# Layer-one batch-1 statistics: fewer tiles measured up front, more measured beside phase 0, and the startup load and measure order rearranged

A Trainium2 kernel in raw Bass, reviewed for correctness before it was run.

## The reference

~~~python
import numpy as np
import jax
import jax.numpy as jnp
def _softmax(x, axis=-1):
    return jax.nn.softmax(x, axis=axis)
def _gelu(x):
    return jax.nn.gelu(x, approximate=True)
def _silu(x):
    return jax.nn.silu(x)
def _sigmoid(x):
    return jax.nn.sigmoid(x)
def _layernorm(x, axis=-1, eps=1e-5):
    m = jnp.mean(x, axis=axis, keepdims=True)
    v = jnp.var(x, axis=axis, keepdims=True)
    return (x - m) / jnp.sqrt(v + eps)
def _scatter_add(tgt, idx, src, axis=0):
    return tgt.at[idx].add(src)
def _segment_sum(src, seg, n):
    return jax.ops.segment_sum(src, seg, n)
kernel_name = 'mk_conv_preact_d2_conv_nhwc384_e450c2'
def setup_inputs(seed: int = 0):
    np.random.seed(seed)
    _w = jnp.asarray
    def _rec_inputs():
        import jax
        import jax.numpy as jnp
        _gk = jax.random.key(seed)
        x = 0.0001064 + 1 * jax.random.normal(jax.random.fold_in(_gk, 1), (2, 256, 256, 384), jnp.float32)
        return x
    x = _rec_inputs()
    def _L0_conv_setup():
        import jax, jax.numpy as jnp
        import numpy as np
        WINDOW = (1, 5, 20)
        FILL = 1.0
        def box_sum(x, axis, w):
            if w == 1:
                return x
            lo = w // 2
            hi = w - lo - 1
            xm = jnp.moveaxis(x, axis, -1)
            shp = xm.shape
            xr = xm.reshape(-1, 1, shp[-1])
            k = jnp.ones((1, 1, w), x.dtype)
            y = jax.lax.conv_general_dilated(xr, k, window_strides=(1,), padding=[(lo, hi)])
            return jnp.moveaxis(y.reshape(shp), -1, axis)
        key = jax.random.key(seed)
        x = jax.random.normal(key, (2, 256, 256, 384), dtype=jnp.float32)
        return {'x': x}
    _L0_conv_all = _L0_conv_setup()
    _L0_conv_in = {k: v for k, v in _L0_conv_all.items() if k in ()}
    del _L0_conv_all
    def _L1_conv_setup():
        import jax, jax.numpy as jnp
        import numpy as np
        WINDOW = (1, 5, 20)
        FILL = 1.0
        def box_sum(x, axis, w):
            if w == 1:
                return x
            lo = w // 2
            hi = w - lo - 1
            xm = jnp.moveaxis(x, axis, -1)
            shp = xm.shape
            xr = xm.reshape(-1, 1, shp[-1])
            k = jnp.ones((1, 1, w), x.dtype)
            y = jax.lax.conv_general_dilated(xr, k, window_strides=(1,), padding=[(lo, hi)])
            return jnp.moveaxis(y.reshape(shp), -1, axis)
        key = jax.random.key(seed)
        x = jax.random.normal(key, (2, 256, 256, 384), dtype=jnp.float32)
        return {'x': x}
    _L1_conv_all = _L1_conv_setup()
    _L1_conv_in = {k: v for k, v in _L1_conv_all.items() if k in ()}
    del _L1_conv_all
    return {
        "x": x,
    }
def reference(x):
    import jax
    import jax.numpy as jnp
    def _L0_conv_ref(x):
        import jax, jax.numpy as jnp
        import numpy as np
        WINDOW = (1, 5, 20)
        FILL = 1.0
        def box_sum(x, axis, w):
            if w == 1:
                return x
            lo = w // 2
            hi = w - lo - 1
            xm = jnp.moveaxis(x, axis, -1)
            shp = xm.shape
            xr = xm.reshape(-1, 1, shp[-1])
            k = jnp.ones((1, 1, w), x.dtype)
            y = jax.lax.conv_general_dilated(xr, k, window_strides=(1,), padding=[(lo, hi)])
            return jnp.moveaxis(y.reshape(shp), -1, axis)
        w0, w1, w2 = WINDOW
        s = box_sum(box_sum(x, 1, w0), 2, w1)
        num = box_sum(s * s, 3, w2)
        d = box_sum(box_sum(box_sum(x * x, 1, w0), 2, w1), 3, w2)
        c0 = box_sum(jnp.ones((x.shape[1],), x.dtype), 0, w0)
        c1 = box_sum(jnp.ones((x.shape[2],), x.dtype), 0, w1)
        norm = c0[:, None] * c1[None, :]
        denum = d * norm[None, :, :, None]
        return jnp.nan_to_num(num / denum, nan=FILL)
    def _L1_conv_ref(x):
        import jax, jax.numpy as jnp
        import numpy as np
        WINDOW = (1, 5, 20)
        FILL = 1.0
        def box_sum(x, axis, w):
            if w == 1:
                return x
            lo = w // 2
            hi = w - lo - 1
            xm = jnp.moveaxis(x, axis, -1)
            shp = xm.shape
            xr = xm.reshape(-1, 1, shp[-1])
            k = jnp.ones((1, 1, w), x.dtype)
            y = jax.lax.conv_general_dilated(xr, k, window_strides=(1,), padding=[(lo, hi)])
            return jnp.moveaxis(y.reshape(shp), -1, axis)
        w0, w1, w2 = WINDOW
        s = box_sum(box_sum(x, 1, w0), 2, w1)
        num = box_sum(s * s, 3, w2)
        d = box_sum(box_sum(box_sum(x * x, 1, w0), 2, w1), 3, w2)
        c0 = box_sum(jnp.ones((x.shape[1],), x.dtype), 0, w0)
        c1 = box_sum(jnp.ones((x.shape[2],), x.dtype), 0, w1)
        norm = c0[:, None] * c1[None, :]
        denum = d * norm[None, :, :, None]
        return jnp.nan_to_num(num / denum, nan=FILL)
    def _gn(v, G=32, eps=1e-5):
        B_, H_, W_, C_ = v.shape
        g = v.reshape(B_, H_, W_, G, C_ // G)
        m = jnp.mean(g, axis=(1, 2, 4), keepdims=True)
        s = jnp.var(g, axis=(1, 2, 4), keepdims=True)
        return ((g - m) / jnp.sqrt(s + eps)).reshape(v.shape)
    def _ln_c(v, eps=1e-6):
        m = jnp.mean(v, axis=-1, keepdims=True)
        s = jnp.var(v, axis=-1, keepdims=True)
        return (v - m) / jnp.sqrt(s + eps)
    def _ln_t(v, eps=1e-5):
        m = jnp.mean(v, axis=-1, keepdims=True)
        s = jnp.var(v, axis=-1, keepdims=True)
        return (v - m) / jnp.sqrt(s + eps)
    def _to_tokens(v):
        B_, H_, W_, C_ = v.shape
        return v.reshape(B_, H_ * W_, C_)
    def _from_tokens(t, like):
        return t.reshape(like.shape)
    x = x + _L0_conv_ref(_gn(x))
    x = x + _L1_conv_ref(_gn(x))
    return x
_drawn_inputs = setup_inputs
def setup_inputs(seed=0):
    import zlib
    import numpy as np
    out = dict(_drawn_inputs(seed))
    spreads = {}
    factors = {}
    for name, (base, spread) in spreads.items():
        noise = np.random.default_rng([zlib.crc32(name.encode()), seed]).standard_normal(out[name].shape)
        drawn = base * np.exp(spread * noise) if base else spread * noise
        out[name] = jnp.asarray(drawn.astype(out[name].dtype))
    for name, factor in factors.items():
        out[name] = (out[name] * factor).astype(out[name].dtype)
    return out
~~~

## The kernel before

This version passed the check below.

~~~python
from contextlib import ExitStack
import concourse.bass as bass
from concourse import mybir
from concourse.alu_op_type import AluOpType as ALU
F32 = mybir.dt.float32
ACT = mybir.ActivationFunctionType
P = 128
GROUPS = 32
EPS = 1e-5
W_BOX = 5
C_BOX = 20
C_LO = C_BOX // 2
C_HI = C_BOX - C_LO - 1
TILE_ROWS = 8
PAIRS = TILE_ROWS // 2
BODY = 2 * PAIRS
TINY = 2.0 ** -100
LN_SCALE = 2.0 ** 38
VAR_SCALE = 2.0 ** -40
LN2 = 0.6931471805599453
LN_TABLES = "natural_log_exp_and_others"
def similarity_layers_kernel(nc, x, out):
    B, H, W, C = x.shape
    HALVES = W // P
    KB = C // P
    CG = C // GROUPS
    SEGS = TILE_ROWS * HALVES
    PSEG = 2 * HALVES
    UNITS = 2 * KB
    TILES = H // TILE_ROWS
    NPAIR = H // 2
    LAYERS = 2
    PHASES = [(layer, b) for layer in range(LAYERS) for b in range(B)]
    NP_ = len(PHASES)
    assert W == 2 * P and C == 3 * P and TILES % 4 == 0 and B == 2 and TILES >= 8
    SPLIT = TILES // 2
    MID = SPLIT // 2
    UPFRONT = 4
    BESIDE = TILES - UPFRONT
    BESIDE_SPLIT = (SPLIT - UPFRONT) // 2
    BESIDE_END = BESIDE // 2
    REACH = W_BOX // 2
    WN = P + REACH
    HALF_COL = [0, P - REACH]
    c_span = [(max(0, P * k - C_HI), min(C, P * (k + 1) + C_LO)) for k in range(KB)]
    def tiles_of(t, b):
        return t[b].rearrange("h (j p) c -> p (h j) c", p=P)
    x1 = nc.dram_tensor("first_layer_out", x.shape, F32, kind="Internal").ap()
    source = [x, x1]
    target = [x1, out]
    with ExitStack() as ctx:
        def sb(name, shape, dt=F32):
            return ctx.enter_context(nc.sbuf_tensor(name, shape, dt))
        def sem(name):
            return ctx.enter_context(nc.semaphore(name))
        x_in = [sb(f"x_in{i}", [P, SEGS, C]) for i in range(2)]
        y_out = [sb(f"y_out{i}", [P, SEGS, C]) for i in range(2)]
        stat_tiles = [x_in[0], x_in[1], y_out[0], y_out[1]]
        centred = [sb(f"centred{i}", [P, PSEG, C]) for i in range(2)]
        square = [sb(f"square{i}", [P, PSEG, C]) for i in range(2)]
        sT = [sb(f"sT{i}", [P, KB, 2 * W]) for i in range(2)]
        tT = [sb(f"tT{i}", [P, KB, 2 * W]) for i in range(2)]
        recip = [sb(f"recip{i}", [P, PSEG, C]) for i in range(2)]
        newton = sb("newton", [P, PSEG, C])
        beside = sb("beside", [P, SEGS, C])
        out_stats = sb("out_stats", [P, GROUPS, SPLIT * 6])
        beside_stats = sb("beside_stats", [P, GROUPS, SPLIT * 6])
        lane_mv = [sb(f"lane_mv{b}", [P, 2, GROUPS, 2]) for b in range(B)]
        stat_tmp = sb("stat_tmp", [P, 5, GROUPS])
        stat_two = sb("stat_two", [P, 3, 2, GROUPS])
        rstd_row = sb("rstd_row", [P, C])
        mean_row = [sb(f"mean_row{i}", [P, C]) for i in range(2)]
        rstd_col = [sb(f"rstd_col{i}", [P, KB]) for i in range(NP_)]
        rvar_col = [sb(f"rvar_col{i}", [P, KB]) for i in range(NP_)]
        band_w = sb("band_w", [P, HALVES, WN])
        band_wc = sb("band_wc", [P, HALVES, WN])
        band_c = [sb(f"band_c{k}", [P, c_span[k][1] - c_span[k][0]]) for k in range(KB)]
        identity = sb("identity", [P, P])
        over_p = sb("over_p", [P, P])
        bias_ln = sb("bias_ln", [P, 1])
        bias_exp = sb("bias_exp", [P, 1])
        bias_var = sb("bias_var", [P, 1])
        bias_rstd = sb("bias_rstd", [P, 1])
        width_ps = [ctx.enter_context(nc.psum_tensor(f"width_ps{i}", [P, 2 * W], F32)) for i in range(3)]
        den_ps = [ctx.enter_context(nc.psum_tensor(f"den_ps{i}", [P, 512], F32)) for i in range(3)]
        num_ps = [ctx.enter_context(nc.psum_tensor(f"num_ps{i}", [P, 512], F32)) for i in range(2)]
        in_landed = [sem(f"in_landed{i}") for i in range(4)]
        out_landed = [sem(f"out_landed{i}") for i in range(2)]
        ones_set = sem("ones_set")
        bands_cut = sem("bands_cut")
        bands_ready = sem("bands_ready")
        constants_ready = sem("constants_ready")
        pool_chain = sem("pool_chain")
        beside_landed = sem("beside_landed")
        beside_done = sem("beside_done")
        tile_measured = sem("tile_measured")
        rows_centred = sem("rows_centred")
        rows_squared = sem("rows_squared")
        width_done = sem("width_done")
        width_taken = sem("width_taken")
        den_done = sem("den_done")
        num_done = sem("num_done")
        log_done = sem("log_done")
        recip_done = sem("recip_done")
        den_used = sem("den_used")
        num_used = sem("num_used")
        ratio_done = sem("ratio_done")
        rows_out = sem("rows_out")
        stats_done = sem("stats_done")
        dve_chain = sem("dve_chain")
        means_asked = sem("means_asked")
        means_given = sem("means_given")
        log_asked = sem("log_asked")
        log_given = sem("log_given")
        params_ready = sem("params_ready")
        def pairs_before(ph):
            return ph * NPAIR
        def in_phase(ph, p):
            return (ph + 1, p - NPAIR) if isinstance(p, int) and p >= NPAIR else (ph, p)
        def is_opening(ph, p, n):
            return ph == 0 and isinstance(p, int) and p < n
        def looped(eng, n, body, peeled, cuts=()):
            calls = {at: call for at, call in cuts}
            starts = sorted({0, n} | set(calls) | {p for p in peeled} | {p + 1 for p in peeled if p + 1 < n})
            for lo, hi in zip(starts, starts[1:]):
                if calls.get(lo) is not None:
                    calls[lo]()
                if lo in peeled:
                    body(lo, lo)
                elif hi > lo:
                    with eng.Fori(lo, hi) as i:
                        body(i, lo)
        def finish_pair(ph):
            return BESIDE_END * BODY if ph == 0 else BODY
        chunk = GROUPS // PAIRS
        with nc.Block() as block:
            @block.sync
            def _(sp):
                view = tiles_of(x, 0)
                def measure_loads(i, lo):
                    for s in range(4):
                        if lo > 0:
                            sp.wait_ge(tile_measured, i * 4 + s - 3)
                        sp.dma_start(stat_tiles[s][:], view[:, bass.ds((i * 4 + s) * SEGS, SEGS), :]
                                     ).then_inc(in_landed[s], 16)
                looped(sp, TILES // 4, measure_loads, [0])
                for s in range(UPFRONT):
                    sp.wait_ge(tile_measured, TILES + s - 3)
                    sp.dma_start(stat_tiles[s][:], tiles_of(x, 1)[:, s * SEGS:(s + 1) * SEGS, :]
                                 ).then_inc(in_landed[s], 16)
                for s in range(2):
                    sp.wait_ge(tile_measured, TILES + UPFRONT - 3 + s)
                    sp.dma_start(x_in[s][:], tiles_of(x, 0)[:, s * SEGS:(s + 1) * SEGS, :]
                                 ).then_inc(in_landed[s], 16)
                def load_beside(n):
                    sp.dma_start(beside[:], tiles_of(x, 1)[:, bass.ds((UPFRONT + n) * SEGS, SEGS), :]
                                 ).then_inc(beside_landed, 16)
                load_beside(0)
                sp.wait_ge(beside_done, 1)
                load_beside(1)
                for ph, (layer, b) in enumerate(PHASES):
                    src = tiles_of(source[layer], b)
                    dst = tiles_of(target[layer], b)
                    bodies = TILES // 2
                    def move_tiles(i, lo):
                        last = lo == bodies - 1
                        for s in range(2):
                            m = i * 2 + s
                            sp.wait_ge(rows_out, pairs_before(ph) + (m + 1) * PAIRS)
                            if not last:
                                sp.dma_start(x_in[s][:], src[:, bass.ds((m + 2) * SEGS, SEGS), :]
                                             ).then_inc(in_landed[s], 16)
                            elif ph + 1 < NP_:
                                nl, nb = PHASES[ph + 1]
                                if nl > 0:
                                    for o in range(2):
                                        sp.wait_ge(out_landed[o], 16 * (TILES // 2) * (nb + 1))
                                sp.dma_start(x_in[s][:], tiles_of(source[nl], nb)[:, s * SEGS:(s + 1) * SEGS, :]
                                             ).then_inc(in_landed[s], 16)
                            sp.dma_start(dst[:, bass.ds(m * SEGS, SEGS), :], y_out[s][:]
                                         ).then_inc(out_landed[s], 16)
                            if ph == 0 and lo < BESIDE_END - 1:
                                sp.wait_ge(beside_done, m + 2)
                                load_beside(m + 2)
                    looped(sp, bodies, move_tiles, [bodies - 1], [(BESIDE_END - 1, None)] if ph == 0 else [])
                for s in range(2):
                    sp.wait_ge(out_landed[s], 16 * (TILES // 2) * NP_)
            def loads_before(ph):
                return (TILES + UPFRONT) // 4 + ph * (TILES // 2)
            @block.gpsimd
            def _(pool):
                pool.wait_ge(ones_set, 1)
                cuts = 0
                for j in range(HALVES):
                    for band in (band_w, band_wc):
                        off = HALF_COL[j] - P * j
                        nc.gpsimd.affine_select(out=band[:, j, :], in_=band[:, j, :], compare_op=ALU.is_ge, fill=0.0,
                                                base=off + REACH, pattern=[[1, WN]], channel_multiplier=-1
                                                ).then_inc(pool_chain, 1)
                        cuts += 1
                        pool.wait_ge(pool_chain, cuts)
                        nc.gpsimd.affine_select(out=band[:, j, :], in_=band[:, j, :], compare_op=ALU.is_ge, fill=0.0,
                                                base=REACH - off, pattern=[[-1, WN]], channel_multiplier=1
                                                ).then_inc(bands_cut, 1)
                for k in range(KB):
                    lo, hi = c_span[k]
                    n = hi - lo
                    nc.gpsimd.affine_select(out=band_c[k][:], in_=band_c[k][:], compare_op=ALU.is_ge, fill=0.0,
                                            base=lo - P * k + C_HI, pattern=[[1, n]], channel_multiplier=-1
                                            ).then_inc(pool_chain, 1)
                    cuts += 1
                    pool.wait_ge(pool_chain, cuts)
                    nc.gpsimd.affine_select(out=band_c[k][:], in_=band_c[k][:], compare_op=ALU.is_ge, fill=0.0,
                                            base=P * k + C_LO - lo, pattern=[[-1, n]], channel_multiplier=1
                                            ).then_inc(bands_cut, 1)
                nc.gpsimd.affine_select(out=identity[:], in_=identity[:], compare_op=ALU.is_equal, fill=0.0, base=0,
                                        pattern=[[1, P]], channel_multiplier=-1).then_inc(bands_cut, 1)
                def centre(ph, p, i, e):
                    slot, g = e // PAIRS, e % PAIRS
                    if isinstance(p, int) and p == 0:
                        pool.wait_ge(params_ready, ph + 1)
                    if g == 0:
                        pool.wait_ge(in_landed[slot], (loads_before(ph) + i + 1) * 16)
                    if not (ph == 0 and isinstance(p, int) and p < 2):
                        pool.wait_ge(width_done, (ph * NPAIR + p - 1) * UNITS)
                    nc.gpsimd.tensor_tensor(centred[e % 2][:], x_in[slot][:, g * PSEG:(g + 1) * PSEG, :],
                                            mean_row[ph % 2][:].unsqueeze(1).to_broadcast([P, PSEG, C]),
                                            ALU.subtract).then_inc(rows_centred, 1)
                def add_ratio(ph, p, i, e):
                    slot, g = e // PAIRS, e % PAIRS
                    pool.wait_ge(ratio_done, ph * NPAIR + p + 1)
                    nc.gpsimd.tensor_tensor(y_out[slot][:, g * PSEG:(g + 1) * PSEG, :],
                                            x_in[slot][:, g * PSEG:(g + 1) * PSEG, :],
                                            y_out[slot][:, g * PSEG:(g + 1) * PSEG, :],
                                            ALU.subtract).then_inc(rows_out, 1)
                centre(0, 0, 0, 0)
                centre(0, 1, 0, 1)
                for ph in range(NP_):
                    def tiles(i, lo):
                        first, last = lo == 0, lo == NPAIR // BODY - 1
                        for e in range(BODY):
                            p = i * BODY + e
                            if last and e + 2 >= BODY:
                                if ph + 1 < NP_:
                                    centre(ph + 1, e + 2 - BODY, 0, e + 2 - BODY)
                            else:
                                centre(ph, p + 2, i + (e + 2) // BODY, (e + 2) % BODY)
                            if e > 0:
                                add_ratio(ph, p - 1, i, e - 1)
                            elif not first:
                                add_ratio(ph, p - 1, i - 1, BODY - 1)
                            elif ph > 0:
                                add_ratio(ph - 1, NPAIR - 1, TILES // 2 - 1, BODY - 1)
                    looped(pool, NPAIR // BODY, tiles, [0, NPAIR // BODY - 1])
                add_ratio(NP_ - 1, NPAIR - 1, TILES // 2 - 1, BODY - 1)
            @block.scalar
            def _(act):
                act.preload_act_table_set(LN_TABLES)
                act.wait_ge(constants_ready, 1)
                def finish_logs(ph):
                    n = ph + 1
                    act.wait_ge(log_asked, n)
                    nc.scalar.activation(stat_tmp[:, 3, :], stat_tmp[:, 2, :], ACT.Ln, bias=bias_var[:],
                                         scale=VAR_SCALE).then_inc(log_given, 1)
                    act.wait_ge(log_given, 2 * n - 1)
                    nc.scalar.activation(stat_tmp[:, 4, :], stat_tmp[:, 3, :], ACT.Exp, bias=bias_rstd[:],
                                         scale=-0.5).then_inc(log_given, 1)
                def squares(ph, p, par, half):
                    if half == 0:
                        act.wait_ge(rows_centred, ph * NPAIR + p + 1)
                        if not is_opening(ph, p, 2):
                            act.wait_ge(width_done, (ph * NPAIR + p - 1) * UNITS)
                    h = slice(half * 2, half * 2 + 2)
                    nc.scalar.activation(square[par][:, h, :], centred[par][:, h, :], ACT.Square
                                         ).then_inc(rows_squared, 1)
                def take(ph, p, par, k, is_t):
                    u = 2 * k + is_t
                    if u == 0:
                        if isinstance(p, int) and p == 0:
                            act.wait_ge(params_ready, ph + 1)
                        if not is_opening(ph, p, 2):
                            act.wait_ge(num_done, (ph * NPAIR + p - 1) * PSEG)
                    act.wait_ge(width_done, (ph * NPAIR + p) * UNITS + u + 1)
                    src = width_ps[u % 3][:]
                    if is_t:
                        nc.scalar.activation(tT[par][:, k, :], src, ACT.Copy, scale=rvar_col[ph][:, k:k + 1]
                                             ).then_inc(width_taken, 1)
                    else:
                        nc.scalar.activation(sT[par][:, k, :], src, ACT.Square, scale=rstd_col[ph][:, k:k + 1]
                                             ).then_inc(width_taken, 1)
                def invert(ph, p, par, i):
                    base = ph * NPAIR
                    if i == 0 and not is_opening(ph, p, 2):
                        act.wait_ge(ratio_done, base + p - 1)
                    act.wait_ge(den_done, (base + p) * PSEG + i + 1)
                    nc.scalar.activation(recip[par][:, i, :], den_ps[i % 3][:, 0:C], ACT.Ln, bias=bias_ln[:],
                                         scale=LN_SCALE).then_inc(log_done, 1)
                    act.wait_ge(log_done, (base + p) * PSEG + i + 1)
                    nc.scalar.activation(recip[par][:, i, :], recip[par][:, i, :], ACT.Exp, bias=bias_exp[:],
                                         scale=-1.0).then_inc(recip_done, 1)
                def step(ph, p, par):
                    (ph1, p1), (ph2, p2) = in_phase(ph, p + 1), in_phase(ph, p + 2)
                    for what in ("S0", "L0", "T0", "L1", "S1", "Q0", "T1", "L2", "Q1", "S2", "T2", "L3"):
                        n = int(what[1])
                        if what[0] == "L":
                            invert(ph, p, par, n)
                        elif what[0] == "Q":
                            if ph2 < NP_:
                                squares(ph2, p2, par, n)
                        elif ph1 < NP_:
                            take(ph1, p1, 1 - par, n, int(what[0] == "T"))
                finish_logs(0)
                for p in range(2):
                    for half in range(2):
                        squares(0, p, p, half)
                for k in range(KB):
                    take(0, 0, 0, k, 0)
                    take(0, 0, 0, k, 1)
                for ph in range(NP_):
                    def pairs(i, lo):
                        step(ph, i * 2, 0)
                        step(ph, i * 2 + 1, 1)
                    looped(act, NPAIR // 2, pairs, [0, NPAIR // 2 - 1],
                           [(finish_pair(ph) // 2, lambda: finish_logs(ph + 1))] if ph + 1 < NP_ else [])
            @block.tensor
            def _(pe):
                pe.wait_ge(bands_ready, 1)
                pe.wait_ge(constants_ready, 1)
                def finish_sums(ph):
                    n = 3 * ph
                    pe.wait_ge(means_asked, n + 1)
                    for half in range(2):
                        last = nc.tensor.matmul(num_ps[0][:, 0:GROUPS], over_p[:], stat_two[:, 0, half, :],
                                                start=(half == 0), stop=(half == 1))
                    last.then_inc(means_given, 1)
                    pe.wait_ge(means_asked, n + 2)
                    for half in range(2):
                        last = nc.tensor.matmul(num_ps[1][:, 0:GROUPS], over_p[:], stat_two[:, 2, half, :],
                                                start=(half == 0), stop=(half == 1))
                    last.then_inc(means_given, 1)
                    pe.wait_ge(means_asked, n + 3)
                    for k in range(KB):
                        last = nc.tensor.transpose(den_ps[0][:, P * k:P * (k + 1)], rstd_row[:, P * k:P * (k + 1)],
                                                   identity[:])
                    last.then_inc(means_given, 1)
                    pe.wait_ge(params_ready, ph + 1)
                def width_unit(ph, p, par, k, is_t):
                    u = 2 * k + is_t
                    if u == 0:
                        pe.wait_ge(rows_centred, ph * NPAIR + p + 1)
                    if u == 1:
                        pe.wait_ge(rows_squared, (ph * NPAIR + p + 1) * 2)
                    if not (is_opening(ph, p, 1) and u < 3):
                        pe.wait_ge(width_taken, (ph * NPAIR + p) * UNITS + u - 2)
                    data = square[par] if is_t else centred[par]
                    band = band_wc if is_t else band_w
                    bank = width_ps[u % 3]
                    for r in range(2):
                        for j in range(HALVES):
                            at = r * W + HALF_COL[j]
                            last = nc.tensor.matmul(bank[:, at:at + WN], data[:, r * 2 + j, P * k:P * (k + 1)],
                                                    band[:, j, :], start=(r == 0 and j == 0),
                                                    stop=(r == 1 and j == 1), skip_group_check=True)
                    last.then_inc(width_done, 1)
                def channel_unit(ph, p, par, i, is_num):
                    seg = (ph * NPAIR + p) * PSEG + i
                    if i == 0 and not is_num:
                        pe.wait_ge(width_taken, (ph * NPAIR + p + 1) * UNITS)
                    if is_num:
                        bank, data = num_ps[i % 2], sT[par]
                        if not (is_opening(ph, p, 1) and i < 2):
                            pe.wait_ge(num_used, seg - 1)
                    else:
                        bank, data = den_ps[i % 3], tT[par]
                        if not (is_opening(ph, p, 1) and i < 3):
                            pe.wait_ge(den_used, seg if i == 0 else seg - 2 if i == 3 else seg - 3)
                    at = (i // 2) * W + (i % 2) * P
                    for k in range(KB):
                        lo, hi = c_span[k]
                        last = nc.tensor.matmul(bank[:, lo:hi], data[:, k, at:at + P], band_c[k][:],
                                                start=(k == 0), stop=(k == KB - 1), skip_group_check=True)
                    last.then_inc(num_done if is_num else den_done, 1)
                def step(ph, p, par):
                    ph1, p1 = in_phase(ph, p + 1)
                    for what in ("S0", "D0", "T0", "D1", "S1", "N0", "T1", "D2", "S2", "N1", "T2", "D3", "N2", "N3"):
                        n = int(what[1])
                        if what[0] in "DN":
                            channel_unit(ph, p, par, n, what[0] == "N")
                        elif ph1 < NP_:
                            width_unit(ph1, p1, 1 - par, n, int(what[0] == "T"))
                finish_sums(0)
                for k in range(KB):
                    width_unit(0, 0, 0, k, 0)
                    width_unit(0, 0, 0, k, 1)
                for ph in range(NP_):
                    def pairs(i, lo):
                        step(ph, i * 2, 0)
                        step(ph, i * 2 + 1, 1)
                    looped(pe, NPAIR // 2, pairs, [0, NPAIR // 2 - 1],
                           [(finish_pair(ph) // 2, lambda: finish_sums(ph + 1))] if ph + 1 < NP_ else [])
            @block.vector
            def _(dve):
                links = [0]
                def link(instruction):
                    links[0] += 1
                    instruction.then_inc(dve_chain, 1)
                    dve.wait_ge(dve_chain, links[0])
                for j in range(HALVES):
                    nc.vector.memset(band_w[:, j, :], 1.0)
                    nc.vector.memset(band_wc[:, j, :], float(W_BOX))
                for k in range(KB):
                    nc.vector.memset(band_c[k][:], 1.0)
                nc.vector.memset(identity[:], 1.0).then_inc(ones_set, 1)
                nc.vector.memset(over_p[:], 0.5 / P)
                nc.vector.memset(bias_ln[:], TINY * LN_SCALE)
                nc.vector.memset(bias_exp[:], LN2 * 38)
                nc.vector.memset(bias_var[:], EPS * VAR_SCALE)
                nc.vector.memset(bias_rstd[:], -LN2 * 20).then_inc(constants_ready, 1)
                def measure(tile, groups, stats, column):
                    for g in groups:
                        last = nc.vector.bn_stats(stats[:, g, bass.ds(column * 6, 6)],
                                                  tile[:, :, CG * g:CG * (g + 1)])
                    return last
                def lane_totals(b, half, groups, stats):
                    for g in groups:
                        last = nc.vector.bn_aggr(lane_mv[b][:, half, g, :], stats[:, g, :])
                    link(last)
                for half in range(2):
                    with dve.Fori(0, SPLIT // 4) as i:
                        for s in range(4):
                            dve.wait_ge(in_landed[s], (half * (SPLIT // 4) + i + 1) * 16)
                            measure(stat_tiles[s], range(GROUPS), out_stats, i * 4 + s).then_inc(tile_measured, 1)
                    dve.wait_ge(tile_measured, (half + 1) * SPLIT)
                    lane_totals(0, half, range(GROUPS), out_stats)
                for s in range(UPFRONT):
                    dve.wait_ge(in_landed[s], (TILES // 4 + 1) * 16)
                    measure(stat_tiles[s], range(GROUPS), beside_stats, s).then_inc(tile_measured, 1)
                dve.wait_ge(bands_cut, 2 * HALVES + KB + 1)
                for d in range(REACH):
                    for j, col in ((0, d), (1, WN - 1 - d)):
                        last = nc.vector.tensor_scalar(band_wc[:, j, col:col + 1], band_w[:, j, col:col + 1],
                                                       float(REACH + 1 + d), None, ALU.mult)
                last.then_inc(bands_ready, 1)
                def finish(ph):
                    b = PHASES[ph][1]
                    asked, logs = 3 * ph, ph + 1
                    mean_l, var_l = lane_mv[b][:, :, :, 0], lane_mv[b][:, :, :, 1]
                    nc.vector.tensor_copy(stat_two[:, 0, :, :], mean_l).then_inc(means_asked, 1)
                    dve.wait_ge(means_given, asked + 1)
                    mean = num_ps[0][:, 0:GROUPS]
                    link(nc.vector.tensor_tensor(stat_two[:, 1, :, :], mean_l,
                                                 mean.unsqueeze(1).to_broadcast([P, 2, GROUPS]), ALU.subtract))
                    link(nc.vector.tensor_tensor(stat_two[:, 1, :, :], stat_two[:, 1, :, :], stat_two[:, 1, :, :],
                                                 ALU.mult))
                    nc.vector.tensor_tensor(stat_two[:, 2, :, :], stat_two[:, 1, :, :], var_l, ALU.add
                                            ).then_inc(means_asked, 1)
                    nc.vector.tensor_copy(mean_row[ph % 2][:].rearrange("p (g c) -> p g c", c=CG),
                                          mean.unsqueeze(2).to_broadcast([P, GROUPS, CG]))
                    dve.wait_ge(means_given, asked + 2)
                    nc.vector.tensor_copy(stat_tmp[:, 2, :], num_ps[1][:, 0:GROUPS]).then_inc(log_asked, 1)
                    dve.wait_ge(log_asked, logs)
                    link(nc.vector.tensor_scalar(stat_tmp[:, 0, :], stat_tmp[:, 2, :], EPS, None, ALU.add))
                    dve.wait_ge(log_given, 2 * logs)
                    link(nc.vector.tensor_tensor(stat_tmp[:, 1, :], stat_tmp[:, 4, :], stat_tmp[:, 4, :], ALU.mult))
                    link(nc.vector.tensor_tensor(stat_tmp[:, 1, :], stat_tmp[:, 1, :], stat_tmp[:, 0, :], ALU.mult))
                    link(nc.vector.tensor_scalar(stat_tmp[:, 1, :], stat_tmp[:, 1, :], -0.5, 1.5, ALU.mult, ALU.add))
                    link(nc.vector.tensor_tensor(stat_tmp[:, 1, :], stat_tmp[:, 1, :], stat_tmp[:, 4, :], ALU.mult))
                    nc.vector.tensor_copy(rstd_row[:].rearrange("p (g c) -> p g c", c=CG),
                                          stat_tmp[:, 1, :].unsqueeze(2).to_broadcast([P, GROUPS, CG])
                                          ).then_inc(means_asked, 1)
                    dve.wait_ge(means_given, asked + 3)
                    link(nc.vector.tensor_copy(rstd_col[ph][:], den_ps[0][:, 0:C].rearrange(
                        "p (k n) -> p k n", n=P)[:, :, 0]))
                    nc.vector.tensor_tensor(rvar_col[ph][:], rstd_col[ph][:], rstd_col[ph][:], ALU.mult
                                            ).then_inc(params_ready, 1)
                    dve.wait_ge(params_ready, ph + 1)
                def approach(ph, p, par, i):
                    dve.wait_ge(recip_done, (ph * NPAIR + p) * PSEG + i + 1)
                    if i == 0 and not is_opening(ph, p, 1):
                        dve.wait_ge(ratio_done, ph * NPAIR + p)
                    nc.vector.scalar_tensor_tensor(newton[:, i, :], den_ps[i % 3][:, 0:C], TINY,
                                                   recip[par][:, i, :], ALU.add, ALU.mult).then_inc(den_used, 1)
                def weigh(ph, p, par, i):
                    dve.wait_ge(num_done, (ph * NPAIR + p) * PSEG + i + 1)
                    nc.vector.scalar_tensor_tensor(recip[par][:, i, :], num_ps[i % 2][:, 0:C], TINY,
                                                   recip[par][:, i, :], ALU.add, ALU.mult).then_inc(num_used, 1)
                def divide(ph, i, p, e):
                    slot, g = e // PAIRS, e % PAIRS
                    dve.wait_ge(num_used, (ph * NPAIR + p + 1) * PSEG)
                    dve.wait_ge(den_used, (ph * NPAIR + p + 1) * PSEG)
                    if g == 0 and not is_opening(ph, p, BODY):
                        dve.wait_ge(out_landed[slot], (ph * (TILES // 2) + i) * 16)
                    nc.vector.scalar_tensor_tensor(y_out[slot][:, g * PSEG:(g + 1) * PSEG, :], newton[:], 2.0,
                                                   recip[e % 2][:], ALU.subtract, ALU.mult).then_inc(ratio_done, 1)
                def measure_output(ph, i, lo, e):
                    q, early = e % PAIRS, e < PAIRS
                    quarter = range(q * chunk, (q + 1) * chunk)
                    layer, b = PHASES[ph]
                    if lo == 0 and early:
                        if not 0 < ph <= B:
                            return
                        tile, column, ends = ph * TILES - 1, TILES - SPLIT - 1, (PHASES[ph - 1][1], 1)
                    elif layer > 0:
                        return
                    else:
                        m = i * 2 + (-1 if early else 0)
                        tile = ph * TILES + m
                        column = m - SPLIT if lo > MID or (lo == MID and not early) else m
                        ends = (b, 0) if lo == MID and early else None
                    if q == 0:
                        dve.wait_ge(rows_out, (tile + 1) * PAIRS)
                    measure(y_out[1 if early else 0], quarter, out_stats, column).then_inc(stats_done, 1)
                    if ends:
                        dve.wait_ge(stats_done, tile * PAIRS + q + 1)
                        lane_totals(*ends, quarter, out_stats)
                def measure_beside(ph, i, lo, e):
                    q = e % PAIRS
                    if ph > 0 or lo >= BESIDE_END or q == 3:
                        return
                    third = range(GROUPS * q // 3, GROUPS * (q + 1) // 3)
                    n = i * 2 + e // PAIRS
                    if lo == BESIDE_SPLIT and e < PAIRS:
                        if q == 0:
                            dve.wait_ge(beside_done, n)
                        lane_totals(1, 0, third, beside_stats)
                    if q == 0:
                        dve.wait_ge(beside_landed, (n + 1) * 16)
                    column = n + UPFRONT - (SPLIT if lo >= BESIDE_SPLIT else 0)
                    last = measure(beside, third, beside_stats, column)
                    if q == 2:
                        last.then_inc(beside_done, 1)
                def finish_next(ph):
                    if ph == 0:
                        dve.wait_ge(beside_done, BESIDE)
                        lane_totals(1, 1, range(GROUPS), beside_stats)
                    finish(ph + 1)
                finish(0)
                for ph in range(NP_):
                    def tiles(i, lo):
                        for e in range(BODY):
                            p, par = i * BODY + e, e % 2
                            approach(ph, p, par, 0)
                            approach(ph, p, par, 1)
                            weigh(ph, p, par, 0)
                            measure_beside(ph, i, lo, e)
                            approach(ph, p, par, 2)
                            weigh(ph, p, par, 1)
                            approach(ph, p, par, 3)
                            weigh(ph, p, par, 2)
                            weigh(ph, p, par, 3)
                            divide(ph, i, p, e)
                            measure_output(ph, i, lo, e)
                    peeled = [0] + [MID] * (PHASES[ph][0] == 0) + [BESIDE_SPLIT] * (ph == 0)
                    looped(dve, NPAIR // BODY, tiles, peeled,
                           [(finish_pair(ph) // BODY, lambda: finish_next(ph))] if ph + 1 < NP_ else [])
def kernel(x):
    import numpy as np
    import concourse.bacc as bacc
    from concourse.bass_utils import run_bass_kernel_spmd
    nc = bacc.Bacc("TRN2", target_bir_lowering=False, num_devices=1, dynamic_dma_scratch_size=1024)
    a = np.ascontiguousarray(x)
    xin = nc.dram_tensor("in_x_dram", a.shape, mybir.dt.from_np(a.dtype), kind="ExternalInput").ap()
    out = nc.dram_tensor("out_0_dram", a.shape, mybir.dt.from_np(a.dtype), kind="ExternalOutput").ap()
    similarity_layers_kernel(nc, xin, out)
    r = run_bass_kernel_spmd(nc, [{"in_x_dram": a}], core_ids=[0])
    return r.results[0]["out_0_dram"]
~~~

## The change

The change shortens the startup before phase 0. Only two tiles of image 1 are measured up front, from the two `y_out` buffers. The first working tiles of image 0 are loaded ahead of them, and `finish(0)` runs before those two tiles are measured, so the other engines can start sooner. The remaining 30 tiles go through `beside` during phase 0, and `beside_done` now counts thirds of a tile. The closing `bn_aggr` for image 1 is spread over the last beside tile instead of standing in front of `finish(1)`.

~~~diff
--- before.py
+++ after.py
@@ -34,9 +34,9 @@
     NP_ = len(PHASES)
     assert W == 2 * P and C == 3 * P and TILES % 4 == 0 and B == 2 and TILES >= 8
     SPLIT = TILES // 2
     MID = SPLIT // 2
-    UPFRONT = 4
+    UPFRONT = 2
     BESIDE = TILES - UPFRONT
     BESIDE_SPLIT = (SPLIT - UPFRONT) // 2
     BESIDE_END = BESIDE // 2
     REACH = W_BOX // 2
@@ -143,21 +143,21 @@
                             sp.wait_ge(tile_measured, i * 4 + s - 3)
                         sp.dma_start(stat_tiles[s][:], view[:, bass.ds((i * 4 + s) * SEGS, SEGS), :]
                                      ).then_inc(in_landed[s], 16)
                 looped(sp, TILES // 4, measure_loads, [0])
-                for s in range(UPFRONT):
-                    sp.wait_ge(tile_measured, TILES + s - 3)
-                    sp.dma_start(stat_tiles[s][:], tiles_of(x, 1)[:, s * SEGS:(s + 1) * SEGS, :]
-                                 ).then_inc(in_landed[s], 16)
                 for s in range(2):
-                    sp.wait_ge(tile_measured, TILES + UPFRONT - 3 + s)
+                    sp.wait_ge(tile_measured, TILES - 3 + s)
                     sp.dma_start(x_in[s][:], tiles_of(x, 0)[:, s * SEGS:(s + 1) * SEGS, :]
                                  ).then_inc(in_landed[s], 16)
+                for s in range(UPFRONT):
+                    sp.wait_ge(tile_measured, TILES - 1 + s)
+                    sp.dma_start(stat_tiles[2 + s][:], tiles_of(x, 1)[:, s * SEGS:(s + 1) * SEGS, :]
+                                 ).then_inc(in_landed[2 + s], 16)
                 def load_beside(n):
                     sp.dma_start(beside[:], tiles_of(x, 1)[:, bass.ds((UPFRONT + n) * SEGS, SEGS), :]
                                  ).then_inc(beside_landed, 16)
                 load_beside(0)
-                sp.wait_ge(beside_done, 1)
+                sp.wait_ge(beside_done, 3)
                 load_beside(1)
                 for ph, (layer, b) in enumerate(PHASES):
                     src = tiles_of(source[layer], b)
                     dst = tiles_of(target[layer], b)
@@ -179,15 +179,15 @@
                                              ).then_inc(in_landed[s], 16)
                             sp.dma_start(dst[:, bass.ds(m * SEGS, SEGS), :], y_out[s][:]
                                          ).then_inc(out_landed[s], 16)
                             if ph == 0 and lo < BESIDE_END - 1:
-                                sp.wait_ge(beside_done, m + 2)
+                                sp.wait_ge(beside_done, (m + 2) * 3)
                                 load_beside(m + 2)
                     looped(sp, bodies, move_tiles, [bodies - 1], [(BESIDE_END - 1, None)] if ph == 0 else [])
                 for s in range(2):
                     sp.wait_ge(out_landed[s], 16 * (TILES // 2) * NP_)
             def loads_before(ph):
-                return (TILES + UPFRONT) // 4 + ph * (TILES // 2)
+                return TILES // 4 + ph * (TILES // 2)
             @block.gpsimd
             def _(pool):
                 pool.wait_ge(ones_set, 1)
                 cuts = 0
@@ -431,11 +431,8 @@
                             dve.wait_ge(in_landed[s], (half * (SPLIT // 4) + i + 1) * 16)
                             measure(stat_tiles[s], range(GROUPS), out_stats, i * 4 + s).then_inc(tile_measured, 1)
                     dve.wait_ge(tile_measured, (half + 1) * SPLIT)
                     lane_totals(0, half, range(GROUPS), out_stats)
-                for s in range(UPFRONT):
-                    dve.wait_ge(in_landed[s], (TILES // 4 + 1) * 16)
-                    measure(stat_tiles[s], range(GROUPS), beside_stats, s).then_inc(tile_measured, 1)
                 dve.wait_ge(bands_cut, 2 * HALVES + KB + 1)
                 for d in range(REACH):
                     for j, col in ((0, d), (1, WN - 1 - d)):
                         last = nc.vector.tensor_scalar(band_wc[:, j, col:col + 1], band_w[:, j, col:col + 1],
@@ -514,28 +511,30 @@
                         dve.wait_ge(stats_done, tile * PAIRS + q + 1)
                         lane_totals(*ends, quarter, out_stats)
                 def measure_beside(ph, i, lo, e):
                     q = e % PAIRS
-                    if ph > 0 or lo >= BESIDE_END or q == 3:
+                    if ph > 0 or lo >= BESIDE_END:
                         return
-                    third = range(GROUPS * q // 3, GROUPS * (q + 1) // 3)
                     n = i * 2 + e // PAIRS
-                    if lo == BESIDE_SPLIT and e < PAIRS:
+                    third = [range(GROUPS * t // 3, GROUPS * (t + 1) // 3) for t in range(3)]
+                    if lo == BESIDE_SPLIT and e < PAIRS and q < 3:
                         if q == 0:
-                            dve.wait_ge(beside_done, n)
-                        lane_totals(1, 0, third, beside_stats)
+                            dve.wait_ge(beside_done, n * 3)
+                        lane_totals(1, 0, third[q], beside_stats)
+                    if lo == BESIDE_END - 1 and e >= PAIRS and q > 0:
+                        dve.wait_ge(beside_done, n * 3 + q)
+                        lane_totals(1, 1, third[q - 1], beside_stats)
+                    if q == 3:
+                        return
                     if q == 0:
                         dve.wait_ge(beside_landed, (n + 1) * 16)
                     column = n + UPFRONT - (SPLIT if lo >= BESIDE_SPLIT else 0)
-                    last = measure(beside, third, beside_stats, column)
-                    if q == 2:
-                        last.then_inc(beside_done, 1)
-                def finish_next(ph):
-                    if ph == 0:
-                        dve.wait_ge(beside_done, BESIDE)
-                        lane_totals(1, 1, range(GROUPS), beside_stats)
-                    finish(ph + 1)
+                    measure(beside, third[q], beside_stats, column).then_inc(beside_done, 1)
                 finish(0)
+                for s in range(UPFRONT):
+                    dve.wait_ge(in_landed[2 + s], (TILES // 4 + 1) * 16)
+                    measure(stat_tiles[2 + s], range(GROUPS), beside_stats, s).then_inc(tile_measured, 1)
+                dve.wait_ge(tile_measured, TILES + UPFRONT)
                 for ph in range(NP_):
                     def tiles(i, lo):
                         for e in range(BODY):
                             p, par = i * BODY + e, e % 2
@@ -549,11 +548,11 @@
                             weigh(ph, p, par, 2)
                             weigh(ph, p, par, 3)
                             divide(ph, i, p, e)
                             measure_output(ph, i, lo, e)
-                    peeled = [0] + [MID] * (PHASES[ph][0] == 0) + [BESIDE_SPLIT] * (ph == 0)
+                    peeled = [0] + [MID] * (PHASES[ph][0] == 0) + [BESIDE_SPLIT, BESIDE_END - 1] * (ph == 0)
                     looped(dve, NPAIR // BODY, tiles, peeled,
-                           [(finish_pair(ph) // BODY, lambda: finish_next(ph))] if ph + 1 < NP_ else [])
+                           [(finish_pair(ph) // BODY, lambda: finish(ph + 1))] if ph + 1 < NP_ else [])
 def kernel(x):
     import numpy as np
     import concourse.bacc as bacc
     from concourse.bass_utils import run_bass_kernel_spmd
~~~

## The check

The check is the build for the chip, then a run in the instruction-level simulator with its race detector on. The run must end, and the outputs must be finite and agree with the reference within bounds. The ways it can end:

A. it passes
B. a data race: two accesses to the same memory (SBUF, PSUM or DRAM) that nothing orders, a PSUM bank conflict among them
C. a semaphore race: a wait that different increments can meet, or an increment or clear that is not ordered with a wait and can change what the wait sees
D. deadlock or hang: instructions wait on each other for ever, whether the build finds the cycle, the simulator stops, or the run times out
E. NaN or inf turns up in an output or on the way
F. wrong values: finite, but they differ from the reference by more than the check allows
G. a read of memory that was never written or still holds another tile's data, or an access out of bounds
H. the build refuses the kernel: no space, an operand or instruction that the hardware rules do not allow, or a check of the builder such as low-precision accumulation
I. the chip stops the program with an error

## The review, before the run

The numbers are TILES 32, SPLIT 16, UPFRONT 2, BESIDE 30, BESIDE_SPLIT 7, BESIDE_END 15, NPAIR 128 and BODY 8.

**Startup slots.** `x_in[s]` is reloaded after `tile_measured >= TILES - 3 + s`, which is 29 or 30. That means tiles 28 and 29, the last users of slots 0 and 1, are measured. `stat_tiles[2 + s]` waits for 31 or 32, so tiles 30 and 31 are measured. All four waits match the slot owners and rise in queue order.

**`in_landed`.** Every slot gets 8 increments of 16 in the measuring pass. Slots 0 and 1 then get the first x tile, and slots 2 and 3 get the upfront tiles, so each reaches 144. DVE waits for `(TILES // 4 + 1) * 16` = 144 on slots 2 and 3. Pool waits for `(loads_before(0) + 0 + 1) * 16` = 144 on slots 0 and 1. `loads_before(1)` = 24, which is 8 + 16 loads per slot, so later phases also line up.

**`y_out` reuse.** The upfront tiles now sit in `y_out` just before `divide` writes it. `dve.wait_ge(tile_measured, TILES + UPFRONT)` = 34 stands before the main loop, and 32 + 2 increments exist. It also orders columns 0 and 1 of `beside_stats` before the later `bn_aggr`.

**`finish(0)` moved earlier.** It needs PE (`means_given`) and ACT (`log_given`), which depend on `bands_ready` and `constants_ready`, both raised earlier by DVE. It needs nothing from SP, so no cycle arises.

**`beside` buffer.** DVE raises `beside_done` three times per tile. SP waits for 3 before load 1, then for `(m + 2) * 3` before load m+2, after tile m+1 is fully measured. Its loop cut at 14 gives m = 0..27, so loads run 0..29 and the highest tile is 31, in bounds. The next x tile is loaded before each beside wait, so Pool and DVE can reach the measurement SP waits for.

**Columns.** For n = 0..13 (bodies 0..6) the column is n+2 = 2..15, and upfront fills 0 and 1. For n = 14..29 the column is n-14 = 0..15. All 16 columns of both halves are written before aggregation.

**Aggregation.** At body 7, e = 0..2, the wait is 14·3 = 42, and each third is aggregated with `link` before its column 0 is overwritten. At body 14, e = 5, 6, 7, n is 29 and the waits are 88, 89 and 90. Each covers the third just measured, and the return for `q == 3` comes after the last aggregation.

**`link` and loops.** `links` is a build-time counter, so a call inside a `Fori` would be wrong. This is the place that deserves the least trust. The DVE starts for phase 0 are 0, 1, 7, 8, 9, 14, 15, 16. Bodies 0, 7, 8 and 14 are peeled, and `peeled` now names `BESIDE_END - 1`, so every `lane_totals` is straight-line. `Fori(15, 16)` has one trip, but the old version already had a one-trip `Fori(7, 8)`.

**`finish(1)` at pair 120.** ACT and PE cut at 60 double pairs, DVE at body 15. Before it, PE has finished channel pair 119 and width pair 120, and Pool needs only `width_done` for pairs up to 120 to centre 122. DVE has passed `num_used` and `den_used` for pair 119, so `num_ps` and `den_ps[0]` are free for the sums. `approach` waited on `recip_done`, so ACT is out of `den_ps` too. Pool first needs `params_ready` = 2 at pair 126.

**`measure_output`.** Body 7 is below MID, and body 8 keeps its own case. Bodies 14 and 15 use `m - SPLIT`, and the `stats_done` counts are unchanged.

**Numerics.** The same tiles enter the same two halves, and `lane_mv[1]` is linked before `finish(1)` reads it.

Chances: A 93, B 2, C 1, D 1, E 0.5, F 1, G 0.5, H 0.5, I 0.5.

Forecast: A

## The result

The version passed the check.

## Which parts matter

Each of these was run through the same check:

- the change without its part at lines 147 to 159 (from `for s in range(UPFRONT):`) of the kernel before: failed with a data race ("RaceCondition: Single-core race (core 0) / WRITE(x_in0) without proper synchronization with prior op WRITE(x_in0) that updates in_landed0 to 144, but this WRITE only waited on in_landed0 >= 128. Both are SDMA packets (numbered per (queue, engine) ring, over the whole run, in the order their producers registered them): prior is packets on HWDGE queue of SP (qSPDynamicHW) engines 0,1,2,3,4,5,6,7,8,9,10,11,12,13,14,15 (#32 on engine 0); current is packets on HWDGE queue of SP (qSPDynamicHW) engines 0,1,2,3,4,5,6,7,8,9,10,11,12,13,14,15 (#34 on engine 0): sa")
- the change without its part at lines 529 to 555 (from `last = measure(beside, third, beside_stats, column)`) of the kernel before: was refused by the build ("ValueError: Slice must be None, int, slice, DynSlice, or RuntimeValue /   line 129, in looped: body(lo, lo) /   line 547, in tiles: measure_beside(ph, i, lo, e)")

## Why

The numbers are TILES 32, UPFRONT 2, BESIDE 30, BESIDE_SPLIT 7 and BESIDE_END 15.

**Startup slots.** Slots 0 and 1 are `x_in`, and slots 2 and 3 are `y_out`. The first working tiles load into `x_in[s]` after `sp.wait_ge(tile_measured, TILES - 3 + s)`, which is 29 and 30. Tiles 28 and 29 were the last measured there. The upfront tiles load into `stat_tiles[2 + s]` after 31 and 32, which covers tiles 30 and 31.

The run without this part, which also put the first `beside_done` wait back from 3 to 1, shows that the part is needed. With UPFRONT 2 the older lines first load image 1 into slots 0 and 1. They then reload `x_in[0]` after `TILES + UPFRONT - 3`, which is 31. That value is met by tile 30 and says nothing about the upfront tile in slot 0. Eight loads take `in_landed0` to 128 and the ninth to 144, which are the two values in the reported race: "updates in_landed0 to 144, but this WRITE only waited on in_landed0 >= 128". With four upfront tiles the older formula gave 33 and 34, which cover the upfront tiles in slots 0 and 1.

**Landing counts.** Each slot now gets one load after its eight measuring loads, so both Pool and DVE wait for 144. `loads_before(0)` is 8. The older expression `(TILES + UPFRONT) // 4` would also give 34 // 4 = 8, so that edit does not change the value.

**`y_out` and `finish(0)`.** `divide` in the opening trip skips its `out_landed` wait. `dve.wait_ge(tile_measured, TILES + UPFRONT)` waits for all 34 measurements before the main loop. `finish(0)` needs nothing from the upfront tiles, and the loads behind them wait for at most 32, which the earlier passes supply.

**`beside`.** Each third now raises `beside_done`, so a tile is worth 3. SP waits for 3, then for `(m + 2) * 3` with m from 0 to 27, at most 87. DVE supplies 90. A wait left at `m + 2` would let a load overwrite a tile still being measured (not run). In SP's code the next `x_in` load precedes this wait, so the wait does not hold back the rows DVE needs to reach that measurement.

**Halves of image 1.** Upfront tiles fill columns 0 and 1, and n = 0..13 fills 2..15. In body 7 each third is aggregated behind `n * 3` = 42 before column 0 of that third is rewritten. In body 14, n is 29 at e = 5, 6, 7. The waits are 88, 89 and 90, each for the third just measured.

**Peeling.** The test `lo == BESIDE_END - 1` is true here because body 14 is peeled, which makes 14 a start of its own. Otherwise bodies 9 to 14 share one loop with `lo` = 9. The second half of `lane_mv[1]` would then never be written before `finish(1)` reads it (not run).

**The second run.** It shows only that the later part must go with the earlier one. `third` became a list of ranges, and the old `measure(beside, third, ...)` then indexes with a range, which the build refuses. The run never reached the simulator, so it says nothing about the new counts.

**Not settled.** The pass covers the version as a whole. No run isolates the factor of 3, the wait for 34, the place of `finish(0)` or the peeled body. No timing is shown, so whether startup became shorter is open.

## On a chip

The pass does not show that startup is faster on a chip: the Trainium skill's page "SBUF — State Buffer" says a VectorE instruction with two SBUF inputs contends with GpSimd instructions that read SBUF, and how that falls out with the new order was not measured. The same skill's page "DMA: Bandwidth & Descriptors" warns against two DMAs in flight on one semaphore. By the code each startup slot has its own semaphore and `beside` has one load in flight at a time, but no chip run is shown.

## The review in hindsight

The forecast of A was right. The deciding step was the startup count: waits of 29 and 30 for `x_in`, and of 31 and 32 for `y_out`, each matched to the last tile measured in that slot, with every slot then reaching 144. The run without that part failed with a race exactly there.

One detail can be added. The review says that "a call inside a `Fori` would be wrong", which holds, because `links` counts at build time. For body 14 a missing peel would show in another way. The guard compares `lo`, which would be 9, so the `lane_totals(1, 1, ...)` calls would not be emitted at all. The conclusion holds either way.

The review also named loop peeling as the place deserving least trust. Of the parts left out, the one that failed in the simulator was the part with the slot reload order, and the reported race is on `x_in0`. The peel was not tested alone.

## What to carry to other kernels

When a count of preloaded tiles changes, recompute for each buffer slot which use was the last and whether the reload's wait value includes it. An offset such as "total minus 3" rests on tiles walking the slots in the assumed rotation: here the older formula, used with two upfront tiles, raced on its first reload. When a helper's variable changes from one range to a list of ranges, every use must change with it, since a mixed state was refused by the build.
